# First full version of the DLRM tower kernel: gathers, three-layer CIN with split-precision matmuls, and MLP, hand-synchronised over five engines

A Trainium2 kernel in raw Bass, reviewed for correctness before it was run.

## The reference

~~~python
import numpy as np
import jax
import jax.numpy as jnp
def _softmax(x, axis=-1):
    return jax.nn.softmax(x, axis=axis)
def _gelu(x):
    return jax.nn.gelu(x, approximate=True)
def _silu(x):
    return jax.nn.silu(x)
def _sigmoid(x):
    return jax.nn.sigmoid(x)
def _layernorm(x, axis=-1, eps=1e-05):
    m = jnp.mean(x, axis=axis, keepdims=True)
    v = jnp.var(x, axis=axis, keepdims=True)
    return (x - m) / jnp.sqrt(v + eps)
def _scatter_add(tgt, idx, src, axis=0):
    return tgt.at[idx].add(src)
def _segment_sum(src, seg, n):
    return jax.ops.segment_sum(src, seg, n)
kernel_name = 'mk_dlrm_tower_d1_rec_r8_9b49f5'
def setup_inputs(seed: int=0):
    np.random.seed(seed)
    _w = jnp.asarray
    def _rec_inputs():
        import jax
        import jax.numpy as jnp
        _tk = jax.random.key(seed)
        dense_ctx = jax.random.normal(jax.random.fold_in(_tk, 190), (1024, 16), jnp.float32)
        ids = jnp.stack([jax.random.randint(jax.random.fold_in(_tk, 200 + f), (1024,), 0, v, jnp.int32) for f, v in enumerate([1250, 12500, 1250, 125000, 12500, 1000, 12500, 125000, 1250, 125000, 1000, 12500, 1000, 1250, 125000, 1250, 12500, 1000, 125000, 1250, 1000, 125000, 125000, 1000, 125000, 1000, 12500, 125000, 125000, 1000, 12500, 125000, 1000, 125000, 12500, 125000, 12500, 125000, 1000])], axis=1)
        tbl_0 = 0.05 * jax.random.normal(jax.random.fold_in(_tk, 500 + 0), (1250, 16), jnp.float32)
        tbl_1 = 0.05 * jax.random.normal(jax.random.fold_in(_tk, 500 + 1), (12500, 16), jnp.float32)
        tbl_2 = 0.05 * jax.random.normal(jax.random.fold_in(_tk, 500 + 2), (1250, 16), jnp.float32)
        tbl_3 = 0.05 * jax.random.normal(jax.random.fold_in(_tk, 500 + 3), (125000, 16), jnp.float32)
        tbl_4 = 0.05 * jax.random.normal(jax.random.fold_in(_tk, 500 + 4), (12500, 16), jnp.float32)
        tbl_5 = 0.05 * jax.random.normal(jax.random.fold_in(_tk, 500 + 5), (1000, 16), jnp.float32)
        tbl_6 = 0.05 * jax.random.normal(jax.random.fold_in(_tk, 500 + 6), (12500, 16), jnp.float32)
        tbl_7 = 0.05 * jax.random.normal(jax.random.fold_in(_tk, 500 + 7), (125000, 16), jnp.float32)
        tbl_8 = 0.05 * jax.random.normal(jax.random.fold_in(_tk, 500 + 8), (1250, 16), jnp.float32)
        tbl_9 = 0.05 * jax.random.normal(jax.random.fold_in(_tk, 500 + 9), (125000, 16), jnp.float32)
        tbl_10 = 0.05 * jax.random.normal(jax.random.fold_in(_tk, 500 + 10), (1000, 16), jnp.float32)
        tbl_11 = 0.05 * jax.random.normal(jax.random.fold_in(_tk, 500 + 11), (12500, 16), jnp.float32)
        tbl_12 = 0.05 * jax.random.normal(jax.random.fold_in(_tk, 500 + 12), (1000, 16), jnp.float32)
        tbl_13 = 0.05 * jax.random.normal(jax.random.fold_in(_tk, 500 + 13), (1250, 16), jnp.float32)
        tbl_14 = 0.05 * jax.random.normal(jax.random.fold_in(_tk, 500 + 14), (125000, 16), jnp.float32)
        tbl_15 = 0.05 * jax.random.normal(jax.random.fold_in(_tk, 500 + 15), (1250, 16), jnp.float32)
        tbl_16 = 0.05 * jax.random.normal(jax.random.fold_in(_tk, 500 + 16), (12500, 16), jnp.float32)
        tbl_17 = 0.05 * jax.random.normal(jax.random.fold_in(_tk, 500 + 17), (1000, 16), jnp.float32)
        tbl_18 = 0.05 * jax.random.normal(jax.random.fold_in(_tk, 500 + 18), (125000, 16), jnp.float32)
        tbl_19 = 0.05 * jax.random.normal(jax.random.fold_in(_tk, 500 + 19), (1250, 16), jnp.float32)
        tbl_20 = 0.05 * jax.random.normal(jax.random.fold_in(_tk, 500 + 20), (1000, 16), jnp.float32)
        tbl_21 = 0.05 * jax.random.normal(jax.random.fold_in(_tk, 500 + 21), (125000, 16), jnp.float32)
        tbl_22 = 0.05 * jax.random.normal(jax.random.fold_in(_tk, 500 + 22), (125000, 16), jnp.float32)
        tbl_23 = 0.05 * jax.random.normal(jax.random.fold_in(_tk, 500 + 23), (1000, 16), jnp.float32)
        tbl_24 = 0.05 * jax.random.normal(jax.random.fold_in(_tk, 500 + 24), (125000, 16), jnp.float32)
        tbl_25 = 0.05 * jax.random.normal(jax.random.fold_in(_tk, 500 + 25), (1000, 16), jnp.float32)
        tbl_26 = 0.05 * jax.random.normal(jax.random.fold_in(_tk, 500 + 26), (12500, 16), jnp.float32)
        tbl_27 = 0.05 * jax.random.normal(jax.random.fold_in(_tk, 500 + 27), (125000, 16), jnp.float32)
        tbl_28 = 0.05 * jax.random.normal(jax.random.fold_in(_tk, 500 + 28), (125000, 16), jnp.float32)
        tbl_29 = 0.05 * jax.random.normal(jax.random.fold_in(_tk, 500 + 29), (1000, 16), jnp.float32)
        tbl_30 = 0.05 * jax.random.normal(jax.random.fold_in(_tk, 500 + 30), (12500, 16), jnp.float32)
        tbl_31 = 0.05 * jax.random.normal(jax.random.fold_in(_tk, 500 + 31), (125000, 16), jnp.float32)
        tbl_32 = 0.05 * jax.random.normal(jax.random.fold_in(_tk, 500 + 32), (1000, 16), jnp.float32)
        tbl_33 = 0.05 * jax.random.normal(jax.random.fold_in(_tk, 500 + 33), (125000, 16), jnp.float32)
        tbl_34 = 0.05 * jax.random.normal(jax.random.fold_in(_tk, 500 + 34), (12500, 16), jnp.float32)
        tbl_35 = 0.05 * jax.random.normal(jax.random.fold_in(_tk, 500 + 35), (125000, 16), jnp.float32)
        tbl_36 = 0.05 * jax.random.normal(jax.random.fold_in(_tk, 500 + 36), (12500, 16), jnp.float32)
        tbl_37 = 0.05 * jax.random.normal(jax.random.fold_in(_tk, 500 + 37), (125000, 16), jnp.float32)
        tbl_38 = 0.05 * jax.random.normal(jax.random.fold_in(_tk, 500 + 38), (1000, 16), jnp.float32)
        _rk = jax.random.fold_in(_tk, 7)
        W_top1 = 0.05 * jax.random.normal(jax.random.fold_in(_tk, 801), (400, 512), jnp.float32)
        W_top2 = 0.0441942 * jax.random.normal(jax.random.fold_in(_tk, 802), (512, 256), jnp.float32)
        W_top3 = 0.0625 * jax.random.normal(jax.random.fold_in(_tk, 803), (256, 1), jnp.float32)
        b_top1 = jnp.zeros((512,), jnp.float32)
        b_top2 = jnp.zeros((256,), jnp.float32)
        return (dense_ctx, ids, tbl_0, tbl_1, tbl_2, tbl_3, tbl_4, tbl_5, tbl_6, tbl_7, tbl_8, tbl_9, tbl_10, tbl_11, tbl_12, tbl_13, tbl_14, tbl_15, tbl_16, tbl_17, tbl_18, tbl_19, tbl_20, tbl_21, tbl_22, tbl_23, tbl_24, tbl_25, tbl_26, tbl_27, tbl_28, tbl_29, tbl_30, tbl_31, tbl_32, tbl_33, tbl_34, tbl_35, tbl_36, tbl_37, tbl_38, W_top1, b_top1, W_top2, b_top2, W_top3)
    dense_ctx, ids, tbl_0, tbl_1, tbl_2, tbl_3, tbl_4, tbl_5, tbl_6, tbl_7, tbl_8, tbl_9, tbl_10, tbl_11, tbl_12, tbl_13, tbl_14, tbl_15, tbl_16, tbl_17, tbl_18, tbl_19, tbl_20, tbl_21, tbl_22, tbl_23, tbl_24, tbl_25, tbl_26, tbl_27, tbl_28, tbl_29, tbl_30, tbl_31, tbl_32, tbl_33, tbl_34, tbl_35, tbl_36, tbl_37, tbl_38, W_top1, b_top1, W_top2, b_top2, W_top3 = _rec_inputs()
    def _L0_rec_setup():
        import jax, jax.numpy as jnp
        import numpy as np
        B, F0, D = (256, 39, 16)
        CROSS = [128, 128, 128]
        key = jax.random.key(seed)
        k0, k1, k2, k3 = jax.random.split(key, 4)
        inputs = jax.random.normal(k0, (B, F0, D), dtype=jnp.float32)
        f0 = jax.random.normal(k1, (F0 * F0, CROSS[0]), dtype=jnp.float32) * 0.05
        f1 = jax.random.normal(k2, (CROSS[0] * F0, CROSS[1]), dtype=jnp.float32) * 0.05
        f2 = jax.random.normal(k3, (CROSS[1] * F0, CROSS[2]), dtype=jnp.float32) * 0.05
        return {'inputs': inputs, 'f0': f0, 'f1': f1, 'f2': f2}
    _L0_rec_all = _L0_rec_setup()
    _L0_rec_in = {k: v for k, v in _L0_rec_all.items() if k in ('f0', 'f1', 'f2')}
    del _L0_rec_all
    return {'dense_ctx': dense_ctx, 'ids': ids, 'tbl_0': tbl_0, 'tbl_1': tbl_1, 'tbl_2': tbl_2, 'tbl_3': tbl_3, 'tbl_4': tbl_4, 'tbl_5': tbl_5, 'tbl_6': tbl_6, 'tbl_7': tbl_7, 'tbl_8': tbl_8, 'tbl_9': tbl_9, 'tbl_10': tbl_10, 'tbl_11': tbl_11, 'tbl_12': tbl_12, 'tbl_13': tbl_13, 'tbl_14': tbl_14, 'tbl_15': tbl_15, 'tbl_16': tbl_16, 'tbl_17': tbl_17, 'tbl_18': tbl_18, 'tbl_19': tbl_19, 'tbl_20': tbl_20, 'tbl_21': tbl_21, 'tbl_22': tbl_22, 'tbl_23': tbl_23, 'tbl_24': tbl_24, 'tbl_25': tbl_25, 'tbl_26': tbl_26, 'tbl_27': tbl_27, 'tbl_28': tbl_28, 'tbl_29': tbl_29, 'tbl_30': tbl_30, 'tbl_31': tbl_31, 'tbl_32': tbl_32, 'tbl_33': tbl_33, 'tbl_34': tbl_34, 'tbl_35': tbl_35, 'tbl_36': tbl_36, 'tbl_37': tbl_37, 'tbl_38': tbl_38, 'W_top1': W_top1, 'b_top1': b_top1, 'W_top2': W_top2, 'b_top2': b_top2, 'W_top3': W_top3, 'L0_rec_f0': _L0_rec_in['f0'], 'L0_rec_f1': _L0_rec_in['f1'], 'L0_rec_f2': _L0_rec_in['f2']}
def reference(dense_ctx, ids, tbl_0, tbl_1, tbl_2, tbl_3, tbl_4, tbl_5, tbl_6, tbl_7, tbl_8, tbl_9, tbl_10, tbl_11, tbl_12, tbl_13, tbl_14, tbl_15, tbl_16, tbl_17, tbl_18, tbl_19, tbl_20, tbl_21, tbl_22, tbl_23, tbl_24, tbl_25, tbl_26, tbl_27, tbl_28, tbl_29, tbl_30, tbl_31, tbl_32, tbl_33, tbl_34, tbl_35, tbl_36, tbl_37, tbl_38, W_top1, b_top1, W_top2, b_top2, W_top3, L0_rec_f0, L0_rec_f1, L0_rec_f2):
    import jax
    import jax.numpy as jnp
    def _L0_rec_ref(inputs, f0, f1, f2):
        import jax, jax.numpy as jnp
        import numpy as np
        B, F0, D = (256, 39, 16)
        CROSS = [128, 128, 128]
        filters = [f0, f1, f2]
        x0 = inputs
        xk = inputs
        outs = []
        for W in filters:
            b, f, d = x0.shape
            g = xk.shape[1]
            z = jnp.einsum('bfd,bgd->bfgd', x0, xk).reshape(b, f * g, d)
            cur = jnp.einsum('bpd,pm->bmd', z, W)
            outs.append(cur)
            xk = cur
        result = jnp.concatenate(outs, axis=1)
        return jnp.sum(result, axis=-1)
    e = jnp.stack([tbl_0[ids[:, 0]], tbl_1[ids[:, 1]], tbl_2[ids[:, 2]], tbl_3[ids[:, 3]], tbl_4[ids[:, 4]], tbl_5[ids[:, 5]], tbl_6[ids[:, 6]], tbl_7[ids[:, 7]], tbl_8[ids[:, 8]], tbl_9[ids[:, 9]], tbl_10[ids[:, 10]], tbl_11[ids[:, 11]], tbl_12[ids[:, 12]], tbl_13[ids[:, 13]], tbl_14[ids[:, 14]], tbl_15[ids[:, 15]], tbl_16[ids[:, 16]], tbl_17[ids[:, 17]], tbl_18[ids[:, 18]], tbl_19[ids[:, 19]], tbl_20[ids[:, 20]], tbl_21[ids[:, 21]], tbl_22[ids[:, 22]], tbl_23[ids[:, 23]], tbl_24[ids[:, 24]], tbl_25[ids[:, 25]], tbl_26[ids[:, 26]], tbl_27[ids[:, 27]], tbl_28[ids[:, 28]], tbl_29[ids[:, 29]], tbl_30[ids[:, 30]], tbl_31[ids[:, 31]], tbl_32[ids[:, 32]], tbl_33[ids[:, 33]], tbl_34[ids[:, 34]], tbl_35[ids[:, 35]], tbl_36[ids[:, 36]], tbl_37[ids[:, 37]], tbl_38[ids[:, 38]]], axis=1)
    z = _L0_rec_ref(e, L0_rec_f0, L0_rec_f1, L0_rec_f2)
    z = z.reshape(z.shape[0], -1)
    h = jnp.concatenate([z, dense_ctx], axis=1)
    h = jnp.maximum(h @ W_top1 + b_top1, 0.0)
    h = jnp.maximum(h @ W_top2 + b_top2, 0.0)
    y = h @ W_top3
    return y
_drawn_inputs = setup_inputs
def setup_inputs(seed=0):
    import zlib
    import numpy as np
    out = dict(_drawn_inputs(seed))
    spreads = {'b_top1': (0.0, 0.585), 'b_top2': (0.0, 0.1)}
    factors = {'tbl_0': 4.526,
     'tbl_1': 4.844,
     'tbl_2': 4.552,
     'tbl_3': 4.688,
     'tbl_4': 4.829,
     'tbl_5': 4.897,
     'tbl_6': 4.766,
     'tbl_7': 4.613,
     'tbl_8': 5.086,
     'tbl_9': 4.443,
     'tbl_10': 4.959,
     'tbl_11': 4.617,
     'tbl_12': 4.577,
     'tbl_13': 4.377,
     'tbl_14': 4.521,
     'tbl_15': 4.856,
     'tbl_16': 5.013,
     'tbl_17': 4.76,
     'tbl_18': 4.857,
     'tbl_19': 4.993,
     'tbl_20': 4.824,
     'tbl_21': 4.673,
     'tbl_22': 4.664,
     'tbl_23': 4.814,
     'tbl_24': 4.531,
     'tbl_25': 4.436,
     'tbl_26': 4.851,
     'tbl_27': 4.768,
     'tbl_28': 4.604,
     'tbl_29': 4.851,
     'tbl_30': 5.043,
     'tbl_31': 4.534,
     'tbl_32': 4.853,
     'tbl_33': 4.572,
     'tbl_34': 4.464,
     'tbl_35': 4.684,
     'tbl_36': 4.722,
     'tbl_37': 4.873,
     'tbl_38': 4.995,
     'L0_rec_f1': 5.242,
     'L0_rec_f2': 8.0}
    for name, (base, spread) in spreads.items():
        noise = np.random.default_rng([zlib.crc32(name.encode()), seed]).standard_normal(out[name].shape)
        drawn = base * np.exp(spread * noise) if base else spread * noise
        out[name] = jnp.asarray(drawn.astype(out[name].dtype))
    for name, factor in factors.items():
        out[name] = (out[name] * factor).astype(out[name].dtype)
    return out
~~~

## The kernel

A first version; none has passed the check yet.

The kernel looks up 39 embeddings per row, forms CIN layers 0 and 1 and the embedding-dimension sums of layer 2 in blocks of 32 rows, and runs the layer-2 matmul and the top MLP once per 128-row tile. Layer 0 uses the symmetry of field pairs. Layer 1 multiplies repeated maps by repeated fields and sends most tiles to TensorE as float32r hi and lo parts, the subtraction being shared between VectorE and GpSimd. Layer 2 sums over the embedding dimension before its matmul. Layer 0 of the next block and the MLP of the previous tile are interleaved with layer 1, and rings of five slots carry `z`, `z_hi` and `z_lo`.

~~~python
from contextlib import ExitStack
import concourse.bass as bass
from concourse import mybir
ALU = mybir.AluOpType
ACT = mybir.ActivationFunctionType
AX = mybir.AxisListType
F32 = mybir.dt.float32
F32R = mybir.dt.float32r
I32 = mybir.dt.int32
P = 128
F = 39
D = 16
M = 128
ROWS = 1024
TILES = ROWS // P
QB = 4
BR = P // QB
NB = BR * D
GR, FR = 32, P // 32
GI, FI = M // GR, (F + FR - 1) // FR
L1 = GI * FI
SH = 3
L0 = 7
XROWS = F + (F - 1) // 2
CH = 4
CR = P // D
HID1, HID2 = 512, 256
H1T, H2T = HID1 // P, HID2 // P
WHOLE = (20, 24, 28, 32, 35, 38)
SPLIT = [i for i in range(L1) if i not in WHOLE]
NS = len(SPLIT)
POOL = [i for s, i in enumerate(SPLIT) if s % 2 == 1 and i < 38][:16]
L0_AFTER = {4 + 2 * k: k for k in range(L0)}
ZR = 5
SR = 5
LAG = 2
X_DMAS = 6
GATHERS = {0: 16, 1: 16, 2: F - 32}
PE_MAP0, PE_CTR, PE_G = 1, 7, (22, 25, 28, 31)
PE_XD, PE_Z2, PE_H1, PE_H2, PE_Y = (33, 35), (1, 3, 4, 5, 6), 10, 14, 18
PE_PREP = (12, 14, 16, 18)
ACT_Z0, ACT_CUR, ACT_CT, ACT_XBD, ACT_CH, ACT_G = 1, 4, 13, 14, 27, (28, 31, 34, 37)
ACT_XD, ACT_Z2, ACT_H1, ACT_H2, ACT_Y = (38, 39), 13, 16, 20, 24
ACT_PREP = (18, 20, 22, 24)
DVE_Z0, DVE_CL = 22, 29
def sequence(with_next):
    out = []
    for i in range(L1):
        out.append((1, i))
        if with_next and i in L0_AFTER:
            out.append((0, L0_AFTER[i]))
    return out
SEQ, SEQ_LAST = sequence(True), sequence(False)
PER = len(SEQ)
def is_split(tile):
    return tile[0] == 1 and tile[1] not in WHOLE
def on_pool(tile):
    return tile[0] == 1 and tile[1] in POOL
def rows_of(tile):
    layer, i = tile
    if layer == 0:
        return SH * F if i < L0 - 1 else 2 * F
    return P if i % FI < FI - 1 else (F - (FI - 1) * FR) * GR
class Place:
    def __init__(self, t, q):
        self.t, self.q = t, q
        fixed = isinstance(t, int)
        self.first_tile = fixed and t == 0
        self.last_tile = fixed and t == TILES - 1
        self.has_prev = not (self.first_tile and q == 0)
        self.has_prev2 = not (self.first_tile and q < 2)
        self.has_next = not (self.last_tile and q == QB - 1)
        self.has_next2 = not (self.last_tile and q >= QB - 2)
        self.seq = SEQ if self.has_next else SEQ_LAST
    def n(self, per, plus=0):
        return self.t * (QB * per) + (self.q * per + plus)
    def tiles(self, per, plus=0):
        return self.t * per + plus
    def done(self, p):
        return self.n(PER, L0 + p + 1)
def run_blocks(eng, body):
    for q in range(QB):
        body(Place(0, q))
    with eng.Fori(1, TILES - 1) as t:
        for q in range(QB):
            body(Place(t, q))
    for q in range(QB):
        body(Place(TILES - 1, q))
def position(tile, seq=SEQ):
    return seq.index(tile)
def slot_before(place, index, ring):
    if index >= ring:
        return index - ring
    if place.has_prev:
        return max(x for x in range(PER) if x % ring == index % ring) - PER
    return max(x for x in range(L0) if x % ring == index % ring) - L0
def cin_tower(nc, a, out):
    with ExitStack() as ctx:
        def sb(name, shape, dt=F32):
            return ctx.enter_context(nc.sbuf_tensor(name, shape, dt))
        def ps(name, shape):
            return ctx.enter_context(nc.psum_tensor(name, shape, F32))
        def sem(name):
            return ctx.enter_context(nc.semaphore(name))
        w0 = sb("w0", [P, L0, M])
        w1_hi = sb("w1_hi", [P, NS, M], F32R)
        w1_lo = sb("w1_lo", [P, NS, M], F32R)
        w1_whole = sb("w1_whole", [P, len(WHOLE), M])
        w2 = sb("w2", [P, F, M])
        wt1 = sb("wt1", [P, 3, HID1])
        wt1_ctx = sb("wt1_ctx", [D, HID1])
        wt2 = sb("wt2", [P, H1T, HID2])
        wt3 = sb("wt3", [P, H2T])
        bt1 = sb("bt1", [P, H1T])
        bt2 = sb("bt2", [P, H2T])
        ident = sb("ident", [P, P])
        rep_r = sb("rep_r", [P, P], F32R)
        mask = sb("mask", [P, CR])
        ids = sb("ids", [P, F], I32)
        emb = sb("emb", [P, F * D])
        x_t = sb("x_t", [F, P, D])
        x_cols = sb("x_cols", [P, P // CR, F])
        x_rep = sb("x_rep", [P, 2, FI, NB])
        x_rot = sb("x_rot", [P, L0 + 1, NB])
        z = sb("z", [P, ZR, NB])
        z_hi = sb("z_hi", [P, SR, NB], F32R)
        z_lo = sb("z_lo", [P, SR, NB], F32R)
        m0_hi = sb("m0_hi", [P, NB], F32R)
        m0_lo = sb("m0_lo", [P, NB], F32R)
        m1 = sb("m1", [P, NB])
        m1_t = sb("m1_t", [P, CH, M])
        x_diag = sb("x_diag", [P, CH, F + 1, CR])
        g2 = sb("g2", [P, F, P])
        z0_tile = sb("z0_tile", [P, P])
        sums = sb("sums", [P, 3, P])
        ctx_t = sb("ctx_t", [D, P])
        y = sb("y", [1, P])
        w1_stage = x_rep[:, 1].rearrange("p f (g m) -> p (f g) m", m=M)
        w1_by_maps = x_rep[:, 1].rearrange("p f (g m) -> p (f g) m", m=M)\
            .rearrange("p (g f) m -> p g f m", f=FI)
        tail = rows_of((1, FI - 1))
        w0_stage = g2[:, 0:L0, :]
        rep = g2[:, L0]
        h1 = g2[:, 0:H1T]
        h2 = g2[:, H1T:H1T + H2T]
        mrep_ps = ps("mrep_ps", [P, 2, NB])
        m0_ps = ps("m0_ps", [P, NB])
        m1_ps = ps("m1_ps", [P, 2, NB])
        g_ps = ps("g_ps", [P, 512])
        t_ps = ps("t_ps", [P, 2, 512])
        x_dram = nc.dram_tensor("x_scratch", (TILES, XROWS, P * D), F32, kind="Internal").ap()
        s_const = sem("s_const")
        s_w1_in = sem("s_w1_in")
        s_pad = sem("s_pad")
        s_w1_hi = sem("s_w1_hi")
        s_w = sem("s_w")
        s_ones = sem("s_ones")
        s_ids = sem("s_ids")
        s_gather = sem("s_gather")
        s_prep = sem("s_prep")
        s_xt = sem("s_xt")
        s_xdram = sem("s_xdram")
        s_xrep = [sem("s_xrep0"), sem("s_xrep1")]
        s_xrot = sem("s_xrot")
        s_xd = sem("s_xd")
        s_xcols = sem("s_xcols")
        s_z = sem("s_z")
        s_hi = sem("s_hi")
        s_lo_v = sem("s_lo_v")
        s_lo_p = sem("s_lo_p")
        s_pe = sem("s_pe")
        s_m0_hi = sem("s_m0_hi")
        s_m0_lo = sem("s_m0_lo")
        s_z0 = sem("s_z0")
        s_z0_tile = sem("s_z0_tile")
        s_mrep = sem("s_mrep")
        s_m1 = sem("s_m1")
        s_m1_tr = sem("s_m1_tr")
        s_m1_t = sem("s_m1_t")
        s_diag = sem("s_diag")
        s_g = sem("s_g")
        s_g2 = sem("s_g2")
        s_z2 = sem("s_z2")
        s_z2_in = sem("s_z2_in")
        s_ctx = sem("s_ctx")
        s_h1_ps = sem("s_h1_ps")
        s_h1 = sem("s_h1")
        s_h2_ps = sem("s_h2_ps")
        s_h2 = sem("s_h2")
        s_y_ps = sem("s_y_ps")
        s_y = sem("s_y")
        s_out = sem("s_out")
        s_met_pe, s_met_pool, s_met_sp = sem("s_met_pe"), sem("s_met_pool"), sem("s_met_sp")
        CONSTS = [
            (w0[0:SH * F, 0:L0 - 1, :], a["w0_a"]), (w0[0:F, L0 - 1, :], a["w0_last_a"]),
            (w0[F:2 * F, L0 - 1, :], a["w0_diag"]),
            (w0_stage[0:SH * F, 0:L0 - 1, :], a["w0_b"]), (w0_stage[0:F, L0 - 1, :], a["w0_last_b"]),
            (ident[:], a["ident"]), (rep, a["rep"]), (mask[:], a["mask"]),
            (w2[:], a["w2"]),
            (wt1[:], a["wt1"]), (wt1_ctx[:], a["wt1_ctx"]), (wt2[:], a["wt2"]), (wt3[:], a["wt3"]),
            (bt1[:], a["bt1"]), (bt2[:], a["bt2"]),
        ]
        ALL_CONSTS = 16 * len(CONSTS)
        block = ctx.enter_context(nc.Block())
        @block.sync
        def _(sp):
            def settled():
                sp.sem_inc(s_met_sp, 1)
            def load_ids(t):
                sp.dma_start(ids[:], a["ids"][bass.ds(t, 1)].rearrange("a p f -> p (a f)"))\
                    .then_inc(s_ids, 16)
            def store_x(t):
                for lo, n in ((0, F), (F, XROWS - F)):
                    sp.dma_start(x_dram[bass.ds(t, 1), lo:lo + n].rearrange("a f c -> f (a c)"),
                                 x_t[0:n].rearrange("f b d -> f (b d)")).then_inc(s_xdram, 16)
            def x_at(t, q, row, pattern):
                return bass.AP(x_dram.tensor, t * (XROWS * P * D) + (row * P * D + q * NB),
                               [*pattern, [1, NB]])
            def load_rep(t, q):
                row = P * D
                for j in range(FR):
                    n = (F - j + FR - 1) // FR
                    sp.dma_start(x_rep[GR * j:GR * (j + 1), q % 2, 0:n, :],
                                 x_at(t, q, j, [[0, GR], [FR * row, n]])).then_inc(s_xrep[q % 2], 16)
            def load_rot(t, q):
                row = P * D
                for s in range(SH):
                    n = L0 if s == 0 else L0 - 1
                    sp.dma_start(x_rot[F * s:F * (s + 1), 0:n, :],
                                 x_at(t, q, 1 + s, [[row, F], [SH * row, n]])).then_inc(s_xrot, 16)
                sp.dma_start(x_rot[F:2 * F, L0 - 1:L0 + 1, :],
                             x_at(t, q, 0, [[row, F], [0, 2]])).then_inc(s_xrot, 16)
                for s in (0, 2):
                    sp.dma_start(x_rot[F * s:F * (s + 1), L0, :],
                                 x_at(t, q, 0, [[row, F]])).then_inc(s_xrot, 16)
            load_ids(0)
            sp.dma_start(w1_by_maps[:, :, 0:FI - 1], a["w1_main"]).then_inc(s_w1_in, 16)
            sp.dma_start(w1_by_maps[0:tail, :, FI - 1], a["w1_tail"]).then_inc(s_w1_in, 16)
            for dst, src in CONSTS:
                sp.dma_start(dst, src).then_inc(s_const, 16)
            sp.wait_ge(s_xt, 4)
            store_x(0)
            sp.wait_ge(s_xdram, 32)
            load_rot(0, 0)
            load_rep(0, 0)
            sp.wait_ge(s_z, L0)
            load_rot(0, 1)
            def body(b):
                if b.q == 0 and not b.last_tile:
                    sp.wait_ge(s_gather, b.tiles(16 * F, 16 * F))
                    settled()
                    load_ids(b.t + 1)
                if b.q == 0 and not b.first_tile:
                    sp.dma_start(ctx_t[:], a["ctx"][bass.ds(b.t - 1, 1)].rearrange("a d r -> d (a r)"))\
                        .then_inc(s_ctx, 16)
                if b.has_next:
                    if b.has_prev:
                        sp.wait_ge(s_z, b.done(position((1, L1 - 1)) - PER))
                    else:
                        sp.wait_ge(s_w1_hi, 1)
                        sp.wait_ge(s_w, 2)
                    settled()
                    load_rep(*((b.t, b.q + 1) if b.q < QB - 1 else (b.t + 1, 0)))
                if b.q == 2 and not b.last_tile:
                    sp.wait_ge(s_xt, b.tiles(4, 8))
                    settled()
                    store_x(b.t + 1)
                    sp.wait_ge(s_xdram, b.tiles(32, 64))
                if b.has_next2:
                    sp.wait_ge(s_z, b.done(position((0, L0 - 1))))
                    settled()
                    load_rot(*((b.t, b.q + 2) if b.q < QB - 2 else (b.t + 1, b.q + 2 - QB)))
                if b.q == 2 and not b.first_tile:
                    sp.wait_ge(s_y, b.tiles(1))
                    settled()
                    sp.dma_start(out[bass.ds(b.t - 1, 1)], y[:])\
                        .then_inc(s_out, 16)
                if b.q == QB - 1 and not b.first_tile:
                    sp.wait_ge(s_out, b.tiles(16))
            run_blocks(sp, body)
            sp.dma_start(ctx_t[:], a["ctx"][TILES - 1]).then_inc(s_ctx, 16)
            sp.wait_ge(s_y, TILES)
            sp.dma_start(out[TILES - 1:TILES], y[:]).then_inc(s_out, 16)
            sp.wait_ge(s_out, 16 * TILES)
        @block.gpsimd
        def _(pool):
            def gather(f):
                nc.gpsimd.indirect_dma_start(
                    emb[:, D * f:D * (f + 1)], None, a[f"tbl_{f}"],
                    bass.IndirectOffsetOnAxis(ap=ids[:, f:f + 1], axis=0)).then_inc(s_gather, 16)
            pool.wait_ge(s_ids, 16)
            for f in range(F):
                gather(f)
            def body(b):
                todo = GATHERS.get(b.q, 0) if not b.last_tile else 0
                f = sum(GATHERS.get(x, 0) for x in range(b.q))
                if todo and b.q == 0:
                    pool.wait_ge(s_prep, b.tiles(4, 4))
                    pool.wait_ge(s_ids, b.tiles(16, 32))
                    pool.sem_inc(s_met_pool, 1)
                order = [x for x in b.seq if is_split(x)]
                for s, tile in enumerate(order):
                    if todo and (b.q == 2 or s % 2 == 0):
                        gather(f)
                        f, todo = f + 1, todo - 1
                    if not on_pool(tile):
                        continue
                    n = rows_of(tile)
                    pool.wait_ge(s_hi, b.n(NS, s + 1))
                    nc.gpsimd.tensor_tensor(z_lo[0:n, s % SR], z[0:n, b.seq.index(tile) % ZR],
                                            z_hi[0:n, s % SR].bitcast(F32), ALU.subtract)\
                        .then_inc(s_lo_p, 1)
                assert todo == 0
            run_blocks(pool, body)
        @block.scalar
        def _(act):
            def copy(dst, src, **kw):
                return nc.scalar.activation(dst, src, ACT.Copy, **kw)
            def move_x(t_count, r):
                act.wait_ge(s_prep, t_count + r + 1)
                copy(x_t[:, :, 4 * r:4 * r + 4].rearrange("f b d -> f d b"),
                     t_ps[0:F, r % 2, :].rearrange("f (d b) -> f d b", d=4)).then_inc(s_xt, 1)
            def move_m0_hi(b_count, after):
                act.wait_ge(s_pe, after)
                if b_count is not None:
                    act.wait_ge(s_mrep, b_count)
                copy(m0_hi[:], m0_ps[:]).then_inc(s_m0_hi, 1)
            def layer2_diag(q, c):
                copy(x_diag[:, :, 0:F, c], x_cols[:, CH * q:CH * (q + 1), :],
                     scale=mask[:, c:c + 1]).then_inc(s_diag, 1)
            def move_g(q, c, count):
                act.wait_ge(s_g, count)
                at = BR * q + CR * c
                copy(g2[:, :, at:at + CR], g_ps[:, 0:F * CR].rearrange("p (f r) -> p f r", r=CR))\
                    .then_inc(s_g2, 1)
                copy(sums[:, 1, at:at + CR], g_ps[:, F * CR:(F + 1) * CR]).then_inc(s_g2, 1)
            def tower_step(step, t_done):
                if step == "z2":
                    act.wait_ge(s_z2, t_done)
                    copy(sums[:, 2], t_ps[:, 1, 0:P]).then_inc(s_z2_in, 1)
                elif step == "h1":
                    act.wait_ge(s_h1_ps, t_done)
                    for m in range(H1T):
                        nc.scalar.activation(h1[:, m], t_ps[:, 1, P * m:P * (m + 1)], ACT.Relu,
                                             bias=bt1[:, m:m + 1]).then_inc(s_h1, 1)
                elif step == "h2":
                    act.wait_ge(s_h2_ps, t_done)
                    for m in range(H2T):
                        nc.scalar.activation(h2[:, m], t_ps[:, 1, P * m:P * (m + 1)], ACT.Relu,
                                             bias=bt2[:, m:m + 1]).then_inc(s_h2, 1)
                else:
                    act.wait_ge(s_y_ps, t_done)
                    copy(y[:], t_ps[0:1, 1, 0:P]).then_inc(s_y, 1)
            act.wait_ge(s_w1_in, 32)
            act.wait_ge(s_pad, 1)
            at = 0
            for lo, hi in runs(SPLIT):
                last = copy(w1_hi[:, at:at + hi - lo], w1_stage[:, lo:hi])
                at += hi - lo
            for s, i in enumerate(WHOLE):
                last = copy(w1_whole[0:rows_of((1, i)), s], w1_stage[0:rows_of((1, i)), i])
            act.wait_ge(s_const, ALL_CONSTS)
            last = copy(rep_r[:], rep)
            last.then_inc(s_w1_hi, 1)
            for r in range(4):
                move_x(0, r)
            move_m0_hi(None, L0)
            def body(b):
                splits = [x for x in b.seq if is_split(x)]
                for tile in b.seq:
                    layer, i = tile
                    if layer == 1:
                        if i == ACT_CUR and b.has_prev:
                            act.wait_ge(s_pe, b.done(-1))
                            if b.has_prev2:
                                act.wait_ge(s_m1_tr, b.n(1, -1))
                            copy(m1[:], m1_ps[:, (b.q - 1) % 2]).then_inc(s_m1, 1)
                        if i == ACT_CT and b.has_prev:
                            act.wait_ge(s_m1_tr, b.n(1))
                            if b.has_prev2:
                                act.wait_ge(s_g, b.n(CH, -CH))
                            copy(m1_t[:], t_ps[:, 0, :].rearrange("p (c m) -> p c m", m=M))\
                                .then_inc(s_m1_t, 1)
                        if 0 <= i - ACT_XBD < CR and b.has_prev:
                            if i == ACT_XBD:
                                act.wait_ge(s_xcols, b.tiles(2, 0 if b.q == 0 else 2))
                            layer2_diag((b.q - 1) % QB, i - ACT_XBD)
                        if i == ACT_CH and b.has_next:
                            move_m0_hi(b.n(GI, GI), b.done(position((0, L0 - 1))))
                        if i in ACT_G and b.has_prev:
                            c = ACT_G.index(i)
                            move_g((b.q - 1) % QB, c, b.n(CH, c + 1 - CH))
                        if b.q == 0 and i in ACT_XD:
                            h = ACT_XD.index(i)
                            act.wait_ge(s_xd, b.tiles(2, h + 1))
                            if not b.first_tile:
                                act.wait_ge(s_diag, b.n(CR))
                            copy(x_cols[:, 8 * h:8 * h + 8],
                                 t_ps[:, h, 0:8 * F].rearrange("p (c f) -> p c f", f=F))\
                                .then_inc(s_xcols, 1)
                        if b.q == 1 and not b.first_tile:
                            for at, step in ((ACT_Z2, "z2"), (ACT_H1, "h1"), (ACT_H2, "h2"), (ACT_Y, "y")):
                                if i == at:
                                    tower_step(step, b.tiles(1))
                        if b.q == 2 and not b.last_tile and i in ACT_PREP:
                            r = ACT_PREP.index(i)
                            if r == 0:
                                act.wait_ge(s_xdram, b.tiles(32, 32))
                                act.wait_ge(s_xd, b.tiles(2, 2))
                            move_x(b.tiles(4, 4), r)
                        if b.q == QB - 1 and i == ACT_Z0:
                            act.wait_ge(s_z0, b.n(1, 1))
                            if not b.first_tile:
                                act.wait_ge(s_h1_ps, b.tiles(1))
                            copy(sums[:, 0], z0_tile[:]).then_inc(s_z0_tile, 1)
                    if is_split(tile):
                        s, n = splits.index(tile), rows_of(tile)
                        act.wait_ge(s_z, b.done(b.seq.index(tile)))
                        if (free := split_slot_free(b, splits, s)) is not None:
                            act.wait_ge(s_pe, free)
                        copy(z_hi[0:n, s % SR], z[0:n, b.seq.index(tile) % ZR]).then_inc(s_hi, 1)
            run_blocks(act, body)
            e = Place(TILES, 0)
            act.wait_ge(s_pe, e.done(-1) - L0)
            act.wait_ge(s_m1_tr, e.n(1, -1))
            copy(m1[:], m1_ps[:, (QB - 1) % 2]).then_inc(s_m1, 1)
            act.wait_ge(s_g, e.n(CH, -CH))
            for c in range(CR):
                layer2_diag(QB - 1, c)
            act.wait_ge(s_m1_tr, e.n(1))
            copy(m1_t[:], t_ps[:, 0, :].rearrange("p (c m) -> p c m", m=M)).then_inc(s_m1_t, 1)
            for c in range(CH):
                move_g(QB - 1, c, e.n(CH, c + 1 - CH))
            for step in ("z2", "h1", "h2", "y"):
                tower_step(step, TILES)
        @block.vector
        def _(dve):
            def zero_layer_products(slot, k):
                n = rows_of((0, k))
                return nc.vector.tensor_tensor(z[0:n, slot], x_rot[0:n, k], x_rot[0:n, L0], ALU.mult)
            def layer0_sums(q):
                nc.vector.tensor_reduce(z0_tile[:, BR * q:BR * (q + 1)],
                                        m0_ps[:].rearrange("p (b d) -> p b d", d=D), AX.X, ALU.add)\
                    .then_inc(s_z0, 1)
            def split_m0(blocks):
                dve.wait_ge(s_m0_hi, blocks)
                nc.vector.tensor_tensor(m0_lo[:], m0_ps[:], m0_hi[:].bitcast(F32), ALU.subtract)\
                    .then_inc(s_m0_lo, 1)
            nc.vector.memset(w1_by_maps[tail:P, :, FI - 1], 0.0).then_inc(s_pad, 1)
            dve.wait_ge(s_const, ALL_CONSTS)
            nc.vector.tensor_tensor(w0[0:SH * F, 0:L0 - 1], w0[0:SH * F, 0:L0 - 1],
                                    w0_stage[0:SH * F, 0:L0 - 1], ALU.add)
            nc.vector.tensor_tensor(w0[0:F, L0 - 1], w0[0:F, L0 - 1], w0_stage[0:F, L0 - 1], ALU.add)
            for c in range(CH):
                last = nc.vector.tensor_copy(x_diag[:, c, F], mask[:])
            last.then_inc(s_w, 1)
            dve.wait_ge(s_w1_hi, 1)
            at = 0
            for lo, hi in runs(SPLIT):
                n = hi - lo
                last = nc.vector.tensor_tensor(w1_lo[:, at:at + n], w1_stage[:, lo:hi],
                                               w1_hi[:, at:at + n].bitcast(F32), ALU.subtract)
                at += n
            last.then_inc(s_w, 1)
            dve.wait_ge(s_xrot, 16 * X_DMAS)
            for k in range(L0):
                if k >= ZR:
                    dve.wait_ge(s_pe, k - ZR + 1)
                zero_layer_products(k % ZR, k).then_inc(s_z, 1)
            dve.wait_ge(s_pe, L0)
            layer0_sums(0)
            split_m0(1)
            def split_z(b, seq, p, shift):
                tile = seq[p]
                if not is_split(tile) or on_pool(tile):
                    return
                s, n = [x for x in seq if is_split(x)].index(tile), rows_of(tile)
                dve.wait_ge(s_hi, b.n(NS, s + 1 - NS * shift))
                nc.vector.tensor_tensor(z_lo[0:n, s % SR], z[0:n, p % ZR],
                                        z_hi[0:n, s % SR].bitcast(F32), ALU.subtract)\
                    .then_inc(s_lo_v, 1)
            def body(b):
                for p, tile in enumerate(b.seq):
                    layer, i = tile
                    if layer == 1:
                        if i % FI == 0:
                            dve.wait_ge(s_mrep, b.n(GI, i // FI + 1))
                        if i == 0:
                            dve.wait_ge(s_xrep[b.q % 2], b.tiles(16 * FR * 2, 16 * FR * (b.q // 2 + 1)))
                        if i == DVE_Z0 and b.has_next:
                            dve.wait_ge(s_pe, b.done(position((0, L0 - 1))))
                            if b.q == QB - 1:
                                dve.wait_ge(s_z0_tile, b.tiles(1, 1))
                            layer0_sums((b.q + 1) % QB)
                        if i == DVE_CL and b.has_next:
                            split_m0(b.n(1, 2))
                    elif i == 0:
                        dve.wait_ge(s_xrot, b.n(16 * X_DMAS, 32 * X_DMAS))
                    wait_slot_free(dve, b, slot_before(b, p, ZR))
                    if layer == 0:
                        zero_layer_products(p % ZR, i).then_inc(s_z, 1)
                    else:
                        n, gi, fi = rows_of(tile), i // FI, i % FI
                        nc.vector.tensor_tensor(z[0:n, p % ZR], mrep_ps[0:n, gi % 2],
                                                x_rep[0:n, b.q % 2, fi], ALU.mult).then_inc(s_z, 1)
                    if p >= LAG:
                        split_z(b, b.seq, p - LAG, 0)
                    elif b.has_prev:
                        split_z(b, SEQ, PER + p - LAG, 1)
            def wait_slot_free(eng, b, before):
                seq, shift, p = (b.seq, 0, before) if before >= 0 else (SEQ, 1, before + PER)
                if before < 0 and not b.has_prev:
                    eng.wait_ge(s_pe, before + L0 + 1)
                    return
                tile = seq[p]
                if not is_split(tile):
                    eng.wait_ge(s_pe, b.done(before))
                elif on_pool(tile):
                    s = [x for x in seq if on_pool(x)].index(tile)
                    eng.wait_ge(s_lo_p, b.n(len(POOL), s + 1 - len(POOL) * shift))
                else:
                    mine = [x for x in seq if is_split(x) and not on_pool(x)]
                    eng.wait_ge(s_lo_v, b.n(len(mine), mine.index(tile) + 1 - len(mine) * shift))
            run_blocks(dve, body)
            e = Place(TILES, 0)
            for p in range(len(SEQ_LAST) - LAG, len(SEQ_LAST)):
                split_z(e, SEQ_LAST, p, 1)
        @block.tensor
        def _(pe):
            def prep(r):
                for d in range(4):
                    last = nc.tensor.transpose(
                        t_ps[0:F, r % 2, P * d:P * (d + 1)],
                        emb[:].rearrange("p (f d) -> p f d", d=D)[:, :, 4 * r + d], ident[:])
                last.then_inc(s_prep, 1)
            def layer0(slot, k, count):
                n = rows_of((0, k))
                pe.wait_ge(s_z, count)
                nc.tensor.matmul(m0_ps[:], w0[0:n, k], z[0:n, slot], start=(k == 0), stop=(k == L0 - 1))\
                    .then_inc(s_pe, 1)
            def repeat_maps(gi, blocks, free):
                pe.wait_ge(s_m0_hi, blocks)
                pe.wait_ge(s_m0_lo, blocks)
                if free is not None:
                    pe.wait_ge(s_z, free)
                rows = slice(GR * gi, GR * (gi + 1))
                nc.tensor.matmul(mrep_ps[:, gi % 2], rep_r[rows], m0_hi[rows], start=True, stop=False)
                nc.tensor.matmul(mrep_ps[:, gi % 2], rep_r[rows], m0_lo[rows], start=False, stop=True)\
                    .then_inc(s_mrep, 1)
            def turn_m1(blocks):
                pe.wait_ge(s_m1, blocks)
                for c in range(CH):
                    last = nc.tensor.transpose(t_ps[:, 0, M * c:M * (c + 1)],
                                               m1[:, P * c:P * (c + 1)], ident[:])
                last.then_inc(s_m1_tr, 1)
            def g_chunk(c, chunks, blocks, diags):
                pe.wait_ge(s_m1_t, blocks)
                pe.wait_ge(s_diag, diags)
                if c == 0:
                    pe.wait_ge(s_w, 1)
                if chunks is not None:
                    pe.wait_ge(s_g2, chunks)
                nc.tensor.matmul(g_ps[:, 0:(F + 1) * CR], m1_t[:, c],
                                 x_diag[:, c].rearrange("p f r -> p (f r)"), start=True, stop=True)\
                    .then_inc(s_g, 1)
            def layer2(part, parts, blocks):
                if part == 0:
                    pe.wait_ge(s_g2, blocks)
                per = (F + parts - 1) // parts
                for f in range(per * part, min(F, per * (part + 1))):
                    last = nc.tensor.matmul(t_ps[:, 1, 0:P], w2[:, f], g2[:, f],
                                            start=(f == 0), stop=(f == F - 1))
                if part == parts - 1:
                    last.then_inc(s_z2, 1)
            def hidden1(t_done):
                pe.wait_ge(s_z2_in, t_done)
                pe.wait_ge(s_z0_tile, t_done)
                pe.wait_ge(s_ctx, t_done * 16)
                for m in range(H1T):
                    cols = slice(P * m, P * (m + 1))
                    for k in range(3):
                        nc.tensor.matmul(t_ps[:, 1, cols], wt1[:, k, cols], sums[:, k],
                                         start=(k == 0), stop=False)
                    last = nc.tensor.matmul(t_ps[:, 1, cols], wt1_ctx[:, cols], ctx_t[:],
                                            start=False, stop=True)
                last.then_inc(s_h1_ps, 1)
            def hidden2(t_done):
                pe.wait_ge(s_h1, t_done * H1T)
                for m in range(H2T):
                    cols = slice(P * m, P * (m + 1))
                    for k in range(H1T):
                        last = nc.tensor.matmul(t_ps[:, 1, cols], wt2[:, k, cols], h1[:, k],
                                                start=(k == 0), stop=(k == H1T - 1))
                last.then_inc(s_h2_ps, 1)
            def output(t_done):
                pe.wait_ge(s_h2, t_done * H2T)
                for k in range(H2T):
                    last = nc.tensor.matmul(t_ps[0:1, 1, 0:P], wt3[:, k:k + 1], h2[:, k],
                                            start=(k == 0), stop=(k == H2T - 1))
                last.then_inc(s_y_ps, 1)
            pe.wait_ge(s_const, ALL_CONSTS)
            pe.wait_ge(s_gather, 16 * F)
            for r in range(4):
                if r >= 2:
                    pe.wait_ge(s_xt, r - 1)
                prep(r)
            pe.wait_ge(s_w, 1)
            for k in range(L0):
                layer0(k % ZR, k, k + 1)
            pe.wait_ge(s_w1_hi, 1)
            repeat_maps(0, 1, None)
            pe.wait_ge(s_w, 2)
            def body(b):
                splits = [x for x in b.seq if is_split(x)]
                by_dve = [x for x in splits if not on_pool(x)]
                by_pool = [x for x in splits if on_pool(x)]
                for p, tile in enumerate(b.seq):
                    layer, i = tile
                    if layer == 0:
                        if i == 0:
                            pe.wait_ge(s_m0_lo, b.n(1, 1))
                            pe.wait_ge(s_z0, b.n(1, 1))
                        layer0(p % ZR, i, b.done(p))
                        continue
                    if i == PE_MAP0:
                        repeat_maps(1, b.n(1, 1),
                                    b.done(position((1, L1 - 1)) - PER) if b.has_prev else None)
                    for gi in (2, 3):
                        if i == FI * (gi - 1) + 1:
                            repeat_maps(gi, b.n(1, 1), b.done(b.seq.index((1, FI * (gi - 1) - 1))))
                    if i == FI * 3 + 1 and b.has_next:
                        repeat_maps(0, b.n(1, 2), b.done(b.seq.index((1, FI * 3 - 1))))
                    if i == PE_CTR and b.has_prev:
                        if b.has_prev2:
                            pe.wait_ge(s_m1_t, b.n(1, -1))
                        if b.q == 1:
                            pe.wait_ge(s_xcols, b.tiles(2, 2))
                        if b.q == 3 and not b.last_tile:
                            pe.wait_ge(s_xt, b.tiles(4, 8))
                        turn_m1(b.n(1))
                    if i in PE_G and b.has_prev:
                        c = PE_G.index(i)
                        chunks = b.n(2 * CH, 2 * c - 2 * CH)
                        if not b.has_prev2 and c == 0:
                            chunks = None
                        g_chunk(c, chunks, b.n(1), b.n(CR))
                    if b.q == 0 and i in PE_XD:
                        h = PE_XD.index(i)
                        pe.wait_ge(s_xt, b.tiles(4, 4))
                        if h == 0 and b.has_prev:
                            pe.wait_ge(s_m1_t, b.n(1))
                        pe.sem_inc(s_met_pe, 1)
                        for c in range(8):
                            rows = slice(CR * (8 * h + c), CR * (8 * h + c + 1))
                            last = nc.tensor.transpose(t_ps[:, h, F * c:F * (c + 1)],
                                                       x_t[:, rows].rearrange("f b d -> f (b d)"),
                                                       ident[0:F, 0:F])
                        last.then_inc(s_xd, 1)
                    if b.q == 1 and not b.first_tile:
                        if i in PE_Z2:
                            if i == PE_Z2[0]:
                                pe.wait_ge(s_xcols, b.tiles(2, 2))
                            layer2(PE_Z2.index(i), len(PE_Z2), b.tiles(2 * CH * QB))
                        if i == PE_H1:
                            hidden1(b.t)
                        if i == PE_H2:
                            hidden2(b.t)
                        if i == PE_Y:
                            output(b.t)
                    if b.q == 2 and not b.last_tile and i in PE_PREP:
                        r = PE_PREP.index(i)
                        if r == 0:
                            pe.wait_ge(s_gather, b.tiles(16 * F, 32 * F))
                            pe.wait_ge(s_m1_t, b.n(1))
                            if not b.first_tile:
                                pe.wait_ge(s_y, b.tiles(1))
                            else:
                                pe.wait_ge(s_xcols, 2)
                        if r >= 2:
                            pe.wait_ge(s_xt, b.tiles(4, 4 + r - 1))
                        if r != 1:
                            pe.sem_inc(s_met_pe, 1)
                        prep(r)
                    bank = m1_ps[:, b.q % 2]
                    first, last_tile = i == 0, i == L1 - 1
                    if first and b.has_prev2:
                        pe.wait_ge(s_m1, b.n(1, -1))
                    n = rows_of(tile)
                    if is_split(tile):
                        s = splits.index(tile)
                        ws = SPLIT.index(i)
                        pe.wait_ge(s_hi, b.n(NS, s + 1))
                        nc.tensor.matmul(bank, w1_hi[0:n, ws], z_hi[0:n, s % SR], start=first, stop=False)
                        nc.tensor.matmul(bank, w1_lo[0:n, ws], z_hi[0:n, s % SR], start=False, stop=False)
                        if on_pool(tile):
                            pe.wait_ge(s_lo_p, b.n(len(by_pool), by_pool.index(tile) + 1))
                        else:
                            pe.wait_ge(s_lo_v, b.n(len(by_dve), by_dve.index(tile) + 1))
                        nc.tensor.matmul(bank, w1_hi[0:n, ws], z_lo[0:n, s % SR], start=False,
                                         stop=last_tile).then_inc(s_pe, 1)
                    else:
                        pe.wait_ge(s_z, b.done(p))
                        nc.tensor.matmul(bank, w1_whole[0:n, WHOLE.index(i)], z[0:n, p % ZR],
                                         start=first, stop=last_tile).then_inc(s_pe, 1)
            run_blocks(pe, body)
            e = Place(TILES, 0)
            pe.wait_ge(s_m1_t, e.n(1, -1))
            turn_m1(e.n(1))
            for c in range(CH):
                g_chunk(c, e.n(2 * CH, 2 * c - 2 * CH), e.n(1), e.n(CR))
            pe.wait_ge(s_y, TILES - 1)
            layer2(0, 1, 2 * CH * QB * TILES)
            hidden1(TILES)
            hidden2(TILES)
            output(TILES)
def runs(tiles):
    out = []
    for i in tiles:
        if out and out[-1][1] == i:
            out[-1][1] = i + 1
        else:
            out.append([i, i + 1])
    return out
def split_slot_free(b, splits, s):
    if s >= SR:
        return b.done(b.seq.index(splits[s - SR]))
    if not b.has_prev:
        return None
    before = [x for x in SEQ if is_split(x)]
    old = max(x for x in range(NS) if x % SR == s % SR)
    return b.done(SEQ.index(before[old]) - PER)
def kernel(**inputs):
    import numpy as np
    import concourse.bacc as bacc
    from concourse.bass_utils import run_bass_kernel_spmd
    x = {k: np.asarray(v) for k, v in inputs.items()}
    f0 = x["L0_rec_f0"].reshape(F, F, M)
    f1 = x["L0_rec_f1"].reshape(F, GI, GR, M)
    field = np.arange(F)
    shift = 1 + np.arange(SH)[:, None] + SH * np.arange(L0 - 1)[None, :]
    first = np.broadcast_to(field[None, :, None], (SH, F, L0 - 1))
    second = (field[None, :, None] + shift[:, None, :]) % F
    last = (field + (F - 1) // 2) % F
    whole = FR * (FI - 1)
    p = np.arange(P)
    arrays = {
        "ids": x["ids"].reshape(TILES, P, F),
        "ctx": x["dense_ctx"].reshape(TILES, P, D).transpose(0, 2, 1),
        "w0_a": f0[first, second].reshape(SH * F, L0 - 1, M),
        "w0_b": f0[second, first].reshape(SH * F, L0 - 1, M),
        "w0_last_a": f0[field, last], "w0_last_b": f0[last, field], "w0_diag": f0[field, field],
        "w1_main": f1[:whole].reshape(FI - 1, FR, GI, GR, M).transpose(1, 3, 2, 0, 4)
        .reshape(P, GI, FI - 1, M),
        "w1_tail": f1[whole:].transpose(0, 2, 1, 3).reshape((F - whole) * GR, GI, M),
        "w2": x["L0_rec_f2"].reshape(F, M, M).transpose(1, 0, 2),
        "wt1": x["W_top1"][:3 * M].reshape(3, M, HID1).transpose(1, 0, 2),
        "wt1_ctx": x["W_top1"][3 * M:],
        "wt2": x["W_top2"].reshape(H1T, P, HID2).transpose(1, 0, 2),
        "wt3": x["W_top3"].reshape(H2T, P).T,
        "bt1": x["b_top1"].reshape(H1T, P).T,
        "bt2": x["b_top2"].reshape(H2T, P).T,
        "ident": np.eye(P, dtype=np.float32),
        "rep": (p[:, None] % GR == p[None, :] % GR).astype(np.float32),
        "mask": (p[:, None] // D == np.arange(CR)[None, :]).astype(np.float32),
        **{f"tbl_{f}": x[f"tbl_{f}"] for f in range(F)},
    }
    arrays = {k: np.ascontiguousarray(v) for k, v in arrays.items()}
    nc = bacc.Bacc("TRN2", target_bir_lowering=False, num_devices=1)
    args = {k: nc.dram_tensor(f"in_{k}", v.shape, mybir.dt.from_np(v.dtype), kind="ExternalInput").ap()
            for k, v in arrays.items()}
    out = nc.dram_tensor("out", (ROWS, 1), F32, kind="ExternalOutput").ap()
    cin_tower(nc, args, out.rearrange("(t r) o -> t (r o)", t=TILES))
    r = run_bass_kernel_spmd(nc, [{f"in_{k}": v for k, v in arrays.items()}], core_ids=[0])
    return r.results[0]["out"]
~~~

## The check

The check is the build for the chip, then a run in the instruction-level simulator with its race detector on. The run must end, and the outputs must be finite and agree with the reference within bounds. The ways it can end:

A. it passes
B. a data race: two accesses to the same memory (SBUF, PSUM or DRAM) that nothing orders, a PSUM bank conflict among them
C. a semaphore race: a wait that different increments can meet, or an increment or clear that is not ordered with a wait and can change what the wait sees
D. deadlock or hang: instructions wait on each other for ever, whether the build finds the cycle, the simulator stops, or the run times out
E. NaN or inf turns up in an output or on the way
F. wrong values: finite, but they differ from the reference by more than the check allows
G. a read of memory that was never written or still holds another tile's data, or an access out of bounds
H. the build refuses the kernel: no space, an operand or instruction that the hardware rules do not allow, or a check of the builder such as low-precision accumulation
I. the chip stops the program with an error

## The review, before the run

**Ring of `z` across a block edge (least trusted).** A block has `PER` = 40 + 7 = 47 positions, and each block starts again at slot 0. `slot_before` takes the largest x below 47 with the same residue mod 5, minus 47. For p = 1 that is x = 46, so `before` = -1, which is tile (1, 39).

Tile 39 is not in `WHOLE`, so it is split. Its index in `SPLIT` is 33, which is odd, but `i < 38` keeps it out of `POOL`. The 34 split tiles therefore fall as 16 on GpSimd and 18 on VectorE, and tile 39 is the last of the 18.

For p = 1 of block n, `wait_slot_free` takes the `s_lo_v` branch with `b.n(len(mine), mine.index(tile) + 1 - len(mine) * shift)` = 18n + 17 + 1 - 18 = 18n. In block 1 that is 18.

The only increments of `s_lo_v` are in `split_z`, on VectorE itself, and it lags by `LAG = 2`. In block 0, p = 2..46 covers positions 0..44, which gives 17 increments. Positions 45 and 46 are left to block 1 through `split_z(b, SEQ, PER + p - LAG, 1)`. At p = 0 this is tile 38, which is whole, so it returns. At p = 1 it is tile 39, but that call stands after both `wait_slot_free` and the p = 1 product.

VectorE therefore waits for 18 while it holds 17, and the eighteenth increment lies behind the wait. TensorE stops at tile 39 of block 0, also on `s_lo_v` ≥ 18. ScalarE then stops in block 1 on values that cannot arrive. Dropping the wait would not help, because the product would overwrite slot 1 before the subtraction reads it.

VectorE does reach p = 1. `s_mrep` ≥ 5 comes from TensorE at i = 31, `s_xrep1` ≥ 64 from `load_rep(0, 1)`, and slot 0 needs `s_pe` ≥ 53 = 7 + 46, which tile 38 supplies. Inside a block the lag is harmless, since position p - 5 is split at p - 3.

**`m0_ps` at the start.** `move_m0_hi(None, L0)` on ScalarE and `layer0_sums(0)` on VectorE both wait only for `s_pe` ≥ 7 and read one bank. The Trainium skill's PSUM page counts two engines reading one bank and quadrant as a collision. If the detector reports read against read, this comes earlier. In later blocks ScalarE reaches i = 27 only after `s_z` of tile 26, which follows the sums issued at 22.

**Space.** The SBUF tensors sum to 212,572 bytes per partition. The Trainium skill's SBUF page leaves about 208 KiB, or 212,992 bytes. It fits, with little room for padding. PSUM takes exactly 8 banks.

**Checked and found safe**
- `x_rot`: six DMAs per load match `X_DMAS`; each reload waits for `s_z` of the last layer-0 product.
- `x_rep`: two buffers, four DMAs each. The w1 staging in half 1 is released by `s_w1_hi` and `s_w` ≥ 2.
- `mrep_ps`: every refill waits for the last product that read the bank.
- `z_hi`/`z_lo`: the `s_pe` wait in `split_slot_free` covers `z_lo` through `s_hi`.
- `g2` with its aliases `h1`, `h2`, `w0_stage`, `rep`: ordered by `s_w`, `s_h1_ps` and `s_y_ps`.
- `emb`, `ids`: gathers wait for `s_prep` and `s_ids`; the gather counts 16 + 16 + 7 = 39.
- MLP waits: TensorE at 10, 14 and 18 waits for ScalarE at 13, 16 and 20; rings of five leave enough lead.
- G chunks: TensorE at 25, 28 and 31 waits for ScalarE at 28, 31 and 34, which is reachable.
- Layouts: wrapped rows reach 57 of 58; the w1 tail is 96 rows with a zeroed pad; the shift-19 and diagonal weights are right.
- Numerics: dropping only lo·lo keeps the float32r error small.

Chances: A 2%, B 5%, C 2%, D 81%, E 1%, F 1%, G 1%, H 6%, I 1%.
Forecast: D.

## The result

The version failed with a data race.

~~~text
PsumBankConflict: PSUM bank conflict (core 0): Activation READ(m0_ps) and the earlier DVE READ(m0_ps) both use PSUM bank 2, partitions 0-31, and nothing orders them: the earlier instruction is DVE instruction #22 and engine Activation is only synchronized with DVE instructions through #21. Two engines may not access one 2048-byte PSUM bank within the same 32-partition quadrant at the same time, reads included and whether or not their bytes overlap (here partitions 0-127 on DVE and 0-127 on Activation): the bank is one single-ported RAM per partition and the hardware does not arbitrate. On trn2 the NEFF runs to completion and NRT reports TRAINIUM_NC_ERROR_TYPE_PSUM_COLLISION (NRT_EXEC_COMPLETED_WITH_ERR, code 1004), a colliding read can return corrupted data and a colliding Activation or DVE write is mostly dropped; measured for every pairing of a PE write, an Activation read or write and a DVE read or write in one block, clean across quadrants and across banks. Order the two with a semaphore wait, or put them on different banks. (neuron-cc's scheduler fences such pairs, in a pass concourse does not run; Tile serializes the accesses to each PSUM bank.)
Prior Instruction I-3374 : DVE TensorReduce wait:S[s_pe]>=7 out=[dt.float32@z0_tile_set:[[128, 128], [1, 32]]] in=[dt.float32@m0_ps_set:[[512, 128], [16, 32], [1, 16]]] op=AluOpType.add axis=AxisListType.X  update:S[s_z0]++1
Current Instruction I-1326 : ACT Activation wait:S[s_pe]>=7 out=[dt.float32r@m0_hi_set:[[512, 128], [1, 512]]] in=[dt.float32@m0_ps_set:[[512, 128], [1, 512]], 0, 1, 0] func=ActivationFunctionType.Copy  update:S[s_m0_hi]++1
~~~

## The repair

A later version passed the same check. Against the failing version:

~~~diff
--- before.py
+++ after.py
@@ -31,7 +31,7 @@
 NS = len(SPLIT)
 POOL = [i for s, i in enumerate(SPLIT) if s % 2 == 1 and i < 38][:16]
 L0_AFTER = {4 + 2 * k: k for k in range(L0)}
-ZR = 5
+ZR = 4
 SR = 5
 LAG = 2
 X_DMAS = 6
@@ -266,6 +266,7 @@
                     settled()
                     store_x(b.t + 1)
                     sp.wait_ge(s_xdram, b.tiles(32, 64))
+                    settled()
                 if b.has_next2:
                     sp.wait_ge(s_z, b.done(position((0, L0 - 1))))
                     settled()
@@ -277,6 +278,7 @@
                         .then_inc(s_out, 16)
                 if b.q == QB - 1 and not b.first_tile:
                     sp.wait_ge(s_out, b.tiles(16))
+                    settled()
             run_blocks(sp, body)
             sp.dma_start(ctx_t[:], a["ctx"][TILES - 1]).then_inc(s_ctx, 16)
             sp.wait_ge(s_y, TILES)
@@ -320,8 +322,9 @@
                 act.wait_ge(s_prep, t_count + r + 1)
                 copy(x_t[:, :, 4 * r:4 * r + 4].rearrange("f b d -> f d b"),
                      t_ps[0:F, r % 2, :].rearrange("f (d b) -> f d b", d=4)).then_inc(s_xt, 1)
-            def move_m0_hi(b_count, after):
+            def move_m0_hi(b_count, after, sums_done):
                 act.wait_ge(s_pe, after)
+                act.wait_ge(s_z0, sums_done)
                 if b_count is not None:
                     act.wait_ge(s_mrep, b_count)
                 copy(m0_hi[:], m0_ps[:]).then_inc(s_m0_hi, 1)
@@ -364,7 +367,7 @@
             last.then_inc(s_w1_hi, 1)
             for r in range(4):
                 move_x(0, r)
-            move_m0_hi(None, L0)
+            move_m0_hi(None, L0, 1)
             def body(b):
                 splits = [x for x in b.seq if is_split(x)]
                 for tile in b.seq:
@@ -386,7 +389,7 @@
                                 act.wait_ge(s_xcols, b.tiles(2, 0 if b.q == 0 else 2))
                             layer2_diag((b.q - 1) % QB, i - ACT_XBD)
                         if i == ACT_CH and b.has_next:
-                            move_m0_hi(b.n(GI, GI), b.done(position((0, L0 - 1))))
+                            move_m0_hi(b.n(GI, GI), b.done(position((0, L0 - 1))), b.n(1, 2))
                         if i in ACT_G and b.has_prev:
                             c = ACT_G.index(i)
                             move_g((b.q - 1) % QB, c, b.n(CH, c + 1 - CH))
~~~

## Which parts matter

Each of these was run through the same check:

- only the part of the repair at lines 34 to 34 (from `ZR = 5`) of the failing version: failed with a data race, as before
- only the part of the repair at lines 269 to 269 (from `if b.has_next2:`) of the failing version: failed with a data race, as before
- only the part of the repair at lines 280 to 280 (from `run_blocks(sp, body)`) of the failing version: failed with a data race, as before
- the repair without its part at lines 34 to 34 (from `ZR = 5`) of the failing version: deadlocked ("DeadlockException: Deadlock detected! / simulate(): machine quiescent with 21 timeline(s) still parked — deadlock: /   core 0 I-116: parked on SemWait { wait: SyncWait { sync_type: semaphore, id: 116, ant_name: Some("s_z"), wait_mode: sem_ge_imm, wait_value: Some(78), wait_reg: None }, receive_overhead_ns: 0 }")
- the repair without its part at lines 269 to 269 (from `if b.has_next2:`) of the failing version: passed the check
- the repair without its part at lines 280 to 280 (from `run_blocks(sp, body)`) of the failing version: passed the check

## Why

**The fault.** At start-up two engines read the layer-0 accumulator `m0_ps` after the same event, and nothing orders one against the other.

- ScalarE runs `move_m0_hi(None, L0)`. It waits only for `act.wait_ge(s_pe, after)` with `after` = 7, then issues `copy(m0_hi[:], m0_ps[:])`.
- VectorE runs `dve.wait_ge(s_pe, L0)`, also 7, then `layer0_sums(0)`, a `tensor_reduce` over all of `m0_ps`.

Both waits open on TensorE's seventh layer-0 matmul. Each reader is ordered after that write, but not against the other reader. The following `split_m0(1)` is ordered, because it waits for `s_m0_hi`.

The numbers in the message can be counted. VectorE issues 1 memset, 2 adds into `w0`, 4 mask copies, 7 `w1_lo` subtractions (`SPLIT` forms 7 runs) and 7 layer-0 products, which makes 21. `layer0_sums(0)` is number 22. Apart from the memset, which it waits for on `s_pad`, ScalarE knows VectorE here through TensorE: `s_pe` ≥ 7 implies `s_z` ≥ 7, which is instruction 21. That is "only synchronized with DVE instructions through #21".

**What removes it.** `act.wait_ge(s_z0, sums_done)`, with `move_m0_hi(None, L0, 1)`, makes ScalarE wait until the reduction has completed. This is a real order, so it cures the conflict. It adds no cycle: `layer0_sums(0)` needs nothing that ScalarE issues after this copy.

The `ZR` line alone and each of the two `settled()` lines alone left the race as before. The `s_z0` lines were not run by themselves. In the loop, ScalarE reaches tile 27 only after waiting for the `s_z` of split tile 26, which VectorE issues after the sums at 22. By the code, the `b.n(1, 2)` wait is therefore a second guard. Dropping it was not run.

**A second fault behind the first.** With everything but `ZR = 4` repaired, the run deadlocked. A block has 47 positions and its ring restarts at slot 0. With `ZR = 5`, slot 1 is last used at position 46 and used again at position 1 of the next block, a distance of 2, equal to `LAG`.

In VectorE's code at p = 1, `wait_slot_free` comes first and asks for `s_lo_v` ≥ 18. The increment that makes 18 is in `split_z(b, SEQ, PER + p - LAG, 1)`, later in the same trip. VectorE waits for its own later instruction.

At that point `s_z` is 7 + 47 + 1 = 55. The reported wait for 78 equals 47 + 7 + 23 + 1, position 23 of block 1. It matches SP's `sp.wait_ge(s_z, b.done(position((0, L0 - 1))))` there, a victim downstream. With `ZR = 4`, slot 2 holds position 46 and is reused at p = 2, a distance of 3. The split at p = 1 then precedes the wait.

**What is unrelated.** With one or the other of the added `settled()` lines in SP left out, the check still passed. Leaving out both was not run. The prologue wait plus `ZR = 4` alone is the smallest repair the code suggests, not run.

**Not settled.** The deadlock report prints one of 21 parked timelines and does not name its engine. The cycle on VectorE comes from counting.

## On a chip

Yes. The Trainium skill's PSUM page reports that a ScalarE read and a VectorE read of one bank and quadrant, overlapping in time, raise `PSUM_COLLISION` (status 1004) and that colliding readers mostly get wrong data. Both reads here cover all 128 partitions of the bank and start on the same `s_pe` count, so an overlap is likely and `m0_hi` or `z0_tile` of the first block could be corrupted; no chip run is shown. By the counting under Why, this version would then hang in block 1 on a chip as well, so it would not reach the completed run that ends with 1004.

## The review in hindsight

The review found the exact place: "`move_m0_hi(None, L0)` on ScalarE and `layer0_sums(0)` on VectorE both wait only for `s_pe` ≥ 7 and read one bank." It then made the outcome conditional with "If the detector reports read against read, this comes earlier" and gave B only 5%.

What was left open there was whether the detector reports two reads. The review itself said that the PSUM page counts them as a collision, and a PSUM bank conflict is listed under B. The order of events was also plain: this stands in the prologue, before any trip of the loop, while the predicted deadlock needs block 1. An unordered pair found in the prologue should have decided the forecast.

The deadlock it put first was real. The repair without `ZR = 4` deadlocked, and the reported wait for 78 fits its account of VectorE stopped at p = 1 of block 1. It was the second failure, not the first. The remark that later blocks order the two readers through tile 26 agrees with the code.

## What to carry to other kernels

When two engines wait for the same producer count and then touch the same PSUM bank, the shared wait orders neither against the other; on PSUM this matters for two reads as well. Check prologue code separately from the loop, since an order that falls out of the loop's flow may be missing there. In a ring that restarts each block, compute the reuse distance across the block edge. If a lagged consumer runs on the waiting engine after the wait, that distance must exceed the lag. When several faults are found, forecast the one the machine reaches first.
